# A change to a kernel

A Trainium2 kernel in Tile for eight cores. Each change is traced through the code before it is run; then its result is given, and at the end why.

## The inputs

From the reference program:

~~~python
kernel_name = 'mk_flamingo_gated_d1_seqx_r8_05314f'
~~~

The reference program's inputs, by name, type and shape, before any split over the cores:

~~~text
x: bfloat16 [8, 56, 128]
ctx_1024: bfloat16 [8, 1500, 128]
g_xattn: bfloat16 [1]
g_ffn: bfloat16 [1]
L0_xattn_w_q: bfloat16 [128, 1024]
L0_xattn_w_k: bfloat16 [128, 1024]
L0_xattn_w_v: bfloat16 [128, 1024]
L0_xattn_w_o: bfloat16 [1024, 128]
L0_ffn_router_w: bfloat16 [128, 14]
L0_ffn_rms_w: bfloat16 [14, 128]
L0_ffn_w1: bfloat16 [14, 128, 256]
L0_ffn_w2: bfloat16 [14, 256, 128]
L0_ffn_rms_w_s: bfloat16 [2, 128]
L0_ffn_w1_s: bfloat16 [2, 128, 256]
L0_ffn_w2_s: bfloat16 [2, 256, 128]
~~~

## The kernel

This version passes the check below.

~~~python
import concourse.bass as bass
import concourse.tile as tile
from concourse import mybir
F32 = mybir.dt.float32
BF16 = mybir.dt.bfloat16
ACT = mybir.ActivationFunctionType
ALU = mybir.AluOpType
AX = mybir.AxisListType
ET = mybir.EngineType
T = 56
D = 128
E_R = 14
E_S = 2
EPS_LN = 1e-5
EPS_RMS = 1.1920929e-07
EPS_GATE = 1e-9
def input_shard_spec():
    core = ("core_a", "core_b", "hbm")
    return {"x": (core, None, None), "ctx_1024": (core, None, None)}
def kernel(tc, ins, outs):
    nc = tc.nc
    with nc.allow_low_precision(reason="bf16 operands of matmuls"):
        with tc.sbuf_pool(name="sb", bufs=1) as sb, tc.psum_pool(name="ps", bufs=1) as ps:
            with tc.manual_schedule(engines={ET.PE, ET.Activation, ET.DVE, ET.SP}):
                _body(tc, nc, ins, outs[0], sb, ps)
def _body(tc, nc, ins, out, sb, ps):
    def st(shape, dt, name):
        return sb.tile(shape, dt, name=name)
    V, S, G, PE = nc.vector, nc.scalar, nc.gpsimd, nc.tensor
    x = st([T, D], BF16, "x")
    ctx = st([D, D], BF16, "ctx")
    wq = [st([D, 512], BF16, f"wq{c}") for c in range(2)]
    wk = [st([D, 512], BF16, f"wk{c}") for c in range(2)]
    wv = st([D, 1024], BF16, "wv")
    wo = st([D, 4, 2, D], BF16, "wo")
    w1 = st([D, 16, 256], BF16, "w1")
    w2 = st([D, 16, 256], BF16, "w2")
    rw = st([D, E_R], BF16, "rw")
    W1, W2 = ins["L0_ffn_w1"], ins["L0_ffn_w2"]
    W1S, W2S = ins["L0_ffn_w1_s"], ins["L0_ffn_w2_s"]
    nc.sync.dma_start(out=x[:], in_=ins["x"][0, :, :])
    nc.sync.dma_start(out=ctx[:], in_=ins["ctx_1024"][0, 0:D, :])
    for c in range(2):
        cs = slice(512 * c, 512 * c + 512)
        nc.sync.dma_start(out=wk[c][:], in_=ins["L0_xattn_w_k"][:, cs])
        nc.sync.dma_start(out=wq[c][:], in_=ins["L0_xattn_w_q"][:, cs])
    nc.sync.dma_start(out=wv[:], in_=ins["L0_xattn_w_v"][:, :])
    nc.sync.dma_start(out=wo[:], in_=ins["L0_xattn_w_o"][:, :].rearrange("(c p t) d -> p c t d", p=D, t=2))
    nc.sync.dma_start(out=rw[:], in_=ins["L0_ffn_router_w"][:, :])
    nc.sync.dma_start(out=w1[:, 0:2], in_=W1S[:, :, :].rearrange("e d f -> d e f"))
    for a in (0, 7):
        nc.sync.dma_start(out=w1[:, 2 + a:9 + a], in_=W1[a:a + 7, :, :].rearrange("e d f -> d e f"))
    nc.sync.dma_start(out=w2[:, 0:2], in_=W2S[:, :, :].rearrange("e (p c) d -> p e (c d)", c=2))
    for a in (0, 7):
        nc.sync.dma_start(out=w2[:, 2 + a:9 + a], in_=W2[a:a + 7, :, :].rearrange("e (p c) d -> p e (c d)", c=2))
    S.preload_act_table_set("natural_log_exp_and_others")
    identf = st([D, D], F32, "identf")
    mask = st([D, 2, 64], BF16, "mask")
    rmsw = st([16, D], BF16, "rmsw")
    gb = st([D, 2], BF16, "gb")
    V.memset(mask[:].rearrange("p a b -> p (a b)").bitcast(F32), 0.0)
    with tc.manual_schedule(engines={ET.Pool}):
        G.memset(identf[:], 0.0)
        G.affine_select(out=identf[:], in_=identf[:], compare_op=ALU.not_equal, fill=1.0,
                        base=0, pattern=[[-1, D]], channel_multiplier=1)
        G.affine_select(out=mask[:], in_=mask[:], compare_op=ALU.is_ge, fill=-100.0,
                        base=0, pattern=[[0, 2], [-1, 64]], channel_multiplier=1)
        G.dma_start(out=gb[:, 0:1], in_=ins["g_xattn"][:].unsqueeze(0).to_broadcast([D, 1]))
        G.dma_start(out=gb[:, 1:2], in_=ins["g_ffn"][:].unsqueeze(0).to_broadcast([D, 1]))
        G.dma_start(out=rmsw[0:2, :], in_=ins["L0_ffn_rms_w_s"][:, :])
        G.dma_start(out=rmsw[2:16, :], in_=ins["L0_ffn_rms_w"][:, :])
    warm = st([D, D], BF16, "warm")
    V.memset(warm[:].bitcast(F32), 0.0)
    def keep_warm(dst, n):
        for _ in range(n):
            PE.matmul(dst[:], warm[:], warm[:], start=True, stop=True)
    cst = st([T, 4], F32, "cst")
    e12 = EPS_LN * EPS_RMS / (1.0 + EPS_RMS)
    for j, v in enumerate((EPS_LN, e12, -0.5)):
        V.memset(cst[:, j:j + 1], v)
    eps1, eps12, mhalf = cst[:, 0:1], cst[:, 1:2], cst[:, 2:3]
    bones = st([D, 2], BF16, "bones")
    V.memset(bones[:], 0.0)
    V.memset(bones[0:64, 0:1], 1.0)
    V.memset(bones[64:128, 1:2], 1.0)
    kz = [st([D, 4, T], BF16, f"k{c}") for c in range(2)]
    vt = st([D, 4, 2, 64], BF16, "vt")
    i100 = st([D, 2, 64], BF16, "i100")
    i2 = st([D, T], BF16, "i2")
    r1 = st([D, 1], BF16, "r1")
    rb_ = st([D, 1], BF16, "r2b")
    xc = st([D, D], BF16, "xc")
    xc2 = st([D, D], BF16, "xc2")
    xct = st([D, D], BF16, "xct")
    me = st([D, E_R], BF16, "me")
    for t in (xc, r1, rb_, xc2, xct, me):
        V.memset(t[:], 0.0)
    ident = st([D, D], BF16, "ident")
    V.memset(vt[:, :, :, T:64], 0.0)
    i56f = identf[0:T, 0:T]
    i56 = ident[0:T, 0:T]
    i8 = st([D, T], BF16, "i8")
    V.tensor_scalar(i100[:], identf[:, None, 0:64].to_broadcast([D, 2, 64]), 100.0, None, ALU.mult)
    V.tensor_copy(ident[:], identf[:])
    V.tensor_scalar(i8[:], identf[:, 0:T], 0.125, None, ALU.mult)
    V.tensor_tensor(i2[:], identf[:, 0:T], identf[:, 64:64 + T], ALU.add)
    def stats(src, name):
        s6 = st([T, 6], F32, name + "6")
        mv = st([T, 2], F32, name + "mv")
        V.bn_stats(s6[:], src)
        V.bn_aggr(mv[:], s6[:])
        return mv
    def rsqrt(r, var, eps, name):
        l = st([T, 1], F32, name + "l")
        S.activation(l[:], var, ACT.Ln, bias=eps)
        S.activation(r, l[:], ACT.Exp, scale=-0.5)
    def mtile(shape, dt, name, bufs=2):
        return ps.tile(shape, dt, name=name, tag="m", bufs=bufs)
    sA = [ps.tile([D, 4, T], F32, name=f"s{c}", tag="s", bufs=2) for c in range(2)]
    sT = [ps.tile([D, 4, T], F32, name=f"st{c}", tag="t", bufs=2) for c in range(2)]
    def mask_s(c):
        PE.matmul(sA[c][:], i100[:].rearrange("p a b -> p (a b)"), mask[:, 0:1, 0:T].to_broadcast([D, 4, T]),
                  start=True, stop=False)
    def mask_t(c):
        PE.matmul(sT[c][:], mask[:].rearrange("q a k -> q (a k)"),
                  i100[:, 0:1, 0:T].to_broadcast([D, 4, T]), start=True, stop=False)
    mv1 = stats(x[:], "s1")
    V.tensor_scalar(xc[0:T], x[:], mv1[:, 0:1], None, ALU.subtract)
    fl0 = ps.tile([D, D], F32, name="fl0", tag="p", bufs=2)
    keep_warm(fl0, 9)
    mask_s(0)
    keep_warm(fl0, 4)
    ctp = mtile([D, T], F32, "ctp")
    PE.matmul(ctp[:], ctx[:], ident[:, 0:T], start=True, stop=True)
    rsqrt(r1[0:T], mv1[:, 1:2], eps1, "r1")
    ct = st([D, T], BF16, "ct")
    V.tensor_copy(ct[:], ctp[:])
    keep_warm(fl0, 3)
    xtp = mtile([D, T], F32, "xtp")
    PE.matmul(xtp[:], xc[:], ident[:, 0:T], start=True, stop=True)
    xt = st([D, T], BF16, "xt")
    V.tensor_copy(xt[:], xtp[:])
    mask_t(0)
    rbs = st([D, T], F32, "rbs")
    q = [st([D, 4, T], BF16, f"q{c}") for c in range(2)]
    def proj_k(c):
        kp = ps.tile([D, 4, T], F32, name=f"kp{c}", tag="p", bufs=2)
        for p in range(4):
            PE.matmul(kp[:, p, :], wk[c][:, p * D:(p + 1) * D], ct[:], start=True, stop=True)
        S.copy(kz[c][:], kp[:])
    def proj_q(c):
        qp = ps.tile([D, 4, T], F32, name=f"qp{c}", tag="p", bufs=2)
        for p in range(4):
            PE.matmul(qp[:, p, :], wq[c][:, p * D:(p + 1) * D], xt[:], start=True, stop=True)
        V.tensor_tensor(q[c][:], qp[:], rbs[:, None, :].to_broadcast([D, 4, T]), ALU.mult)
    lo_hi = (slice(0, 64), slice(64, 128))
    rows = (slice(0, T), slice(64, 64 + T))
    def scores(c):
        for p in range(4):
            for a in range(2):
                PE.matmul(sA[c][rows[a], p, :], q[c][lo_hi[a], p, :], kz[c][lo_hi[a], p, :],
                          start=False, stop=(p == 3))
    def scores_t(c):
        for p in range(4):
            for a in range(2):
                PE.matmul(sT[c][rows[a], p, :], kz[c][lo_hi[a], p, :], q[c][lo_hi[a], p, :],
                          start=False, stop=False)
    nm, e, pn = [None] * 2, [None] * 2, [None] * 2
    def negmax(c):
        nm[c] = st([D, 4], BF16, f"nm{c}")
        V.tensor_reduce(nm[c][:], sA[c][:], axis=AX.X, op=ALU.max, negate=True)
    def add_max(c):
        for p in range(4):
            for a in range(2):
                PE.matmul(sT[c][rows[a], p, :], nm[c][rows[a], p:p + 1].to_broadcast([T, T]), i2[rows[a], :],
                          start=False, stop=(p == 3))
    def expo(c):
        e[c] = st([D, 4, T], BF16, f"e{c}")
        S.activation(e[c][:], sT[c][:], ACT.Exp)
    def norm1(c):
        z = mtile([T, 8], F32, f"z{c}")
        for j in range(4):
            PE.matmul(z[:, 2 * j:2 * j + 2], e[c][:, j, :], bones[:], start=True, stop=True)
        r = st([T, 8], BF16, f"r{c}")
        V.reciprocal(r[:], z[:])
        return r
    def norm2(c, r):
        rb = ps.tile([D, 4, T], F32, name=f"rb{c}", tag="s", bufs=2)
        for a in range(2):
            for p in range(4):
                PE.matmul(rb[64 * a:64 * a + 64, p, :], r[:, 2 * p + a:2 * p + a + 1].to_broadcast([T, 64]), i56,
                          start=True, stop=True)
        pn[c] = st([D, 4, T], BF16, f"pn{c}")
        V.tensor_tensor(pn[c][:], e[c][:], rb[:], ALU.mult)
    proj_k(0)
    rbp = mtile([D, T], F32, "rbp")
    PE.matmul(rbp[:], r1[:].to_broadcast([D, D]), i8[:], start=True, stop=True)
    V.tensor_copy(rbs[:], rbp[:])
    flm = mtile([D, D], F32, "flm")
    keep_warm(flm, 1)
    proj_q(0)
    mask_s(1)
    keep_warm(flm, 1)
    mask_t(1)
    proj_k(1)
    proj_q(1)
    scores(0)
    negmax(0)
    scores_t(0)
    vp = ps.tile([D, 4, 2, T], F32, name="vp", tag="p", bufs=2)
    for c in range(4):
        for t in range(2):
            PE.matmul(vp[:, c, t, :], wv[:, 2 * D * c + t:2 * D * (c + 1):2], ct[:], start=True, stop=True)
    S.copy(vt[:, :, :, 0:T], vp[:])
    scores(1)
    negmax(1)
    add_max(0)
    expo(0)
    scores_t(1)
    u = [st([D, 4, D], BF16, f"u{k}") for k in range(2)]
    ups = [ps.tile([D, 4, D], F32, name=f"up{k}", tag="p", bufs=2) for k in range(2)]
    def make_u(cs):
        for c in cs:
            for t in range(2):
                for g in range(4):
                    r32 = slice(32 * g, 32 * g + 32)
                    PE.matmul(ups[g // 2][lo_hi[g % 2], c, :], vt[r32, c, t, :], wo[r32, c, t, :],
                              start=(t == 0), stop=(t == 1), tile_position=(32 * g, 64 * (g % 2)))
    make_u((0, 1))
    add_max(1)
    rr0 = norm1(0)
    expo(1)
    make_u((2, 3))
    for k in range(2):
        S.copy(u[k][:], ups[k][:])
    rr1 = norm1(1)
    norm2(0, rr0)
    norm2(1, rr1)
    rtp = mtile([D, 16], BF16, "rtp")
    PE.transpose(rtp[:], rmsw[:], ident[0:16, 0:16])
    rt = st([D, 16], BF16, "rt")
    S.copy(rt[:], rtp[:])
    rwx = st([D, 16, T], BF16, "rwx")
    G.tensor_copy(rwx[:], rt[:].unsqueeze(2).to_broadcast([D, 16, T]))
    fl3 = ps.tile([D, D], F32, name="fl3", tag="t", bufs=2)
    keep_warm(fl3, 2)
    tg = st([D, 2], F32, "tg")
    eg = st([D, 2], F32, "eg")
    S.activation(eg[:], gb[:], ACT.Exp, scale=2.0)
    V.tensor_scalar(eg[:], eg[:], 1.0, None, ALU.add)
    V.reciprocal(eg[:], eg[:])
    V.tensor_scalar(tg[:], eg[:], -2.0, 1.0, ALU.mult, ALU.add)
    o = ps.tile([T, D], F32, name="o", tag="s", bufs=2)
    for i, p in enumerate((0, 2, 1, 3, 4, 6, 5, 7)):
        PE.matmul(o[:], pn[p // 4][:, p % 4, :], u[p % 2][:, p // 2, :], start=(i == 0), stop=(i == 7))
    x2 = st([T, D], F32, "x2")
    V.scalar_tensor_tensor(x2[:], o[:], tg[0:T, 0:1], x[:], ALU.mult, ALU.add)
    fl4 = ps.tile([D, D], F32, name="fl4", tag="s", bufs=2)
    keep_warm(fl4, 16)
    mv2 = stats(x2[:], "s2")
    V.tensor_scalar(xc2[0:T], x2[:], mv2[:, 0:1], None, ALU.subtract)
    seen = st([D, 1], BF16, "seen")
    V.tensor_copy(seen[:], rwx[:, 0, 0:1])
    rsqrt(rb_[0:T], mv2[:, 1:2], eps12, "r2")
    S.preload_act_table_set("silu_and_others")
    htp = mtile([D, T], F32, "htp")
    PE.matmul(htp[:], xc2[:], ident[:, 0:T], start=True, stop=True)
    va = st([T, 1], F32, "va")
    ra_ = st([T, 1], F32, "r2a")
    G.tensor_tensor(va[:], mv2[:, 1:2], eps1, ALU.add)
    G.tensor_tensor(ra_[:], va[:], mhalf, ALU.pow)
    V.tensor_copy(xct[:, 0:T], htp[:])
    rbp2 = mtile([D, T], F32, "rbp2")
    PE.matmul(rbp2[:], rb_[:].to_broadcast([D, D]), ident[:, 0:T], start=True, stop=True)
    lp = mtile([D, E_R], F32, "lp")
    PE.matmul(lp[:], xct[:], rw[:], start=True, stop=True)
    ys = st([D, 16, T], BF16, "ys")
    ht = st([D, T], BF16, "ht")
    def scale_y(i):
        V.tensor_tensor(ys[:, 4 * i:4 * i + 4, :], ht[:, None, :].to_broadcast([D, 4, T]),
                        rwx[:, 4 * i:4 * i + 4, :], ALU.mult)
    keep_warm(fl4, 6)
    m8 = st([T, 8], F32, "m8")
    mid = st([T, 1], F32, "mid")
    dl = st([T, E_R], F32, "dl")
    sel = st([T, E_R], F32, "sel")
    uu = st([T, E_R], F32, "uu")
    th = st([T, E_R], F32, "th")
    V.tensor_tensor(ht[:], xct[:, 0:T], rbp2[:], ALU.mult)
    V.max(m8[:], lp[0:T])
    scale_y(0)
    V.tensor_scalar(mid[:], m8[:, 0:1], m8[:, 1:2], -0.5, ALU.add, ALU.mult)
    scale_y(1)
    lgm = st([T, E_R], F32, "lgm")
    V.tensor_scalar(lgm[:], lp[0:T], mid[:], ra_[:], ALU.add, ALU.mult)
    V.tensor_scalar(sel[:], lp[0:T], m8[:, 1:2], None, ALU.is_ge)
    S.activation(uu[:], lgm[:], ACT.Tanh)
    V.scalar_tensor_tensor(me[0:T], uu[:], 1.0, sel[:], ALU.add, ALU.mult)
    scale_y(2)
    V.tensor_scalar(dl[:], lp[0:T], m8[:, 0:1], ra_[:], ALU.subtract, ALU.mult)
    scale_y(3)
    hps, hs, hg = [], [], []
    def ffn1(i):
        hp = ps.tile([D, 4, 2, T], F32, name=f"hp{i}", tag="p" if i < 2 else "t", bufs=2)
        for j in range(4):
            for c in range(2):
                PE.matmul(hp[:, j, c, :], w1[:, 4 * i + j, c::2], ys[:, 4 * i + j, :], start=True, stop=True)
        hps.append(hp)
    gs3 = st([D, 4, T], BF16, "gs3")
    gbc = []
    def gates(lo, hi, tag):
        g = ps.tile([D, hi - lo, T], F32, name=f"g{lo}", tag=tag, bufs=2)
        for ex_ in range(lo, hi):
            PE.matmul(g[:, ex_ - lo, :], me[:, ex_ - 2:ex_ - 1].to_broadcast([D, D]), ident[:, 0:T],
                      start=True, stop=True)
        gbc.append(g)
    def silu(i):
        s = st([D, 4, 2, T], BF16, f"hs{i}")
        S.activation(s[:], hps[i][:], ACT.Silu)
        hs.append(s)
    ffn1(0)
    ffn1(1)
    gates(2, 8, "s")
    gates(8, 12, "s")
    ffn1(2)
    ffn1(3)
    silu(0)
    gates(12, 16, "p")
    S.activation(th[:], dl[:], ACT.Tanh, scale=0.5)
    silu(1)
    silu(2)
    S.copy(gs3[:], gbc[2][:])
    silu(3)
    osh = mtile([T, D], F32, "osh")
    for ex_ in range(2):
        for c in range(2):
            PE.matmul(osh[:], hs[0][:, ex_, c, :], w2[:, ex_, c * D:(c + 1) * D],
                      start=(ex_ + c == 0), stop=(ex_ + c == 2))
    dn = st([T, E_R], F32, "dn")
    ex = st([T, E_R], F32, "ex")
    junk = st([T, E_R], F32, "junk")
    zz = st([T, 2], F32, "zz")
    rd = st([T, 1], F32, "rd")
    rn = st([T, 1], F32, "rn")
    xs = st([T, D], F32, "xs")
    def gate(i):
        lo = 2 if i == 0 else 0
        g = st([D, 4, 2, T], BF16, f"hg{i}")
        gsrc = (gbc[0][:, 0:2, :], gbc[0][:, 2:6, :], gbc[1][:], gs3[:])[i]
        V.tensor_tensor(g[:, lo:], hs[i][:, lo:],
                        gsrc.unsqueeze(2).to_broadcast([D, 4 - lo, 2, T]), ALU.mult)
        hg.append(g)
    V.tensor_scalar(dn[:], th[:], -1.0, 1.0, ALU.mult, ALU.add)
    gate(0)
    V.reciprocal(dn[:], dn[:])
    gate(1)
    V.scalar_tensor_tensor(ex[:], th[:], 1.0, dn[:], ALU.add, ALU.mult, accum_out=zz[:, 0:1])
    gate(2)
    V.scalar_tensor_tensor(junk[:], ex[:], 1.0, sel[:], ALU.mult, ALU.mult, accum_out=zz[:, 1:2])
    gate(3)
    V.tensor_scalar(rd[:], zz[:, 0:1], EPS_GATE, zz[:, 1:2], ALU.mult, ALU.add)
    V.tensor_scalar(rn[:], zz[:, 1:2], tg[0:T, 1:2], 0.5, ALU.mult, ALU.mult)
    V.reciprocal(rd[:], rd[:])
    V.scalar_tensor_tensor(xs[:], osh[:], tg[0:T, 1:2], x2[:], ALU.mult, ALU.add)
    V.tensor_scalar(rd[:], rd[:], rn[:], None, ALU.mult)
    oro = mtile([T, D], F32, "oro")
    for ex_ in range(2, 16):
        for c in range(2):
            PE.matmul(oro[:], hg[ex_ // 4][:, ex_ % 4, c, :], w2[:, ex_, c * D:(c + 1) * D],
                      start=(ex_ == 2 and c == 0), stop=(ex_ == 15 and c == 1))
    mine = st([T, D], BF16, "mine")
    V.scalar_tensor_tensor(mine[:], oro[:], rd[:], xs[:], ALU.mult, ALU.add)
    every = st([T // 2, 8, 2, D], BF16, "every")
    with tc.collective(replica_groups=[list(range(8))], shared_outs=[every[:]], sems=1) as cc:
        (recv,) = cc.sems
        inc = 0
        for c in range(2):
            inc += cc.remote_dma_broadcast_einops(every[:, :, c, :], mine[c::2, :], remote_sem=recv,
                                                  repeat="R p f -> S p R f")
        cc.wait_inc(recv, inc, acquire=[every[:]])
    nc.sync.dma_start(out=out[:, :, :].rearrange("r (p c) f -> p r (c f)", c=2),
                      in_=every[:].rearrange("p r c f -> p r (c f)"))
~~~

## The check

Each version is built for the chip and then run in the instruction-level simulator with its race detector on. The run must end, and the outputs must be finite and agree with the reference within bounds. A version can fail by a data race, a semaphore race, a deadlock, NaN or inf, wrong values, a read of memory that it has not written, or a refusal by the build. The simulator fills memory that was never written with NaN and refuses most reads of bytes that still belong to an earlier tile. Tile gives a tile its slot at its first write; tiles of one tag take their slots in the order in which the code first writes them, while other ready work may be reordered; a deadlock over slots is found when the kernel is built. The race detector takes semaphore waits and drains, with what follows from them, as order. Queue order serves between TensorE's matmuls and transposes, except in the row-tile case below; on another engine it does not order a compute instruction's write after an earlier compute instruction's read, whatever the distance. It also counts as data races, when nothing orders them, two engines on one PSUM bank and 32-partition quadrant, reads included; two matmuls from different row tiles of one tiling mode into one bank and quadrant; and two Pool instructions in which different Q7 cores both read or both write the same 16 partitions, the cores being counted from each operand's start partition. A wait on an engine's compute instruction covers its earlier compute instructions. Most reads of SBUF or PSUM bytes last written under another tensor's name are refused, padding included.

## Change 1, to the kernel above

~~~diff
--- before.py
+++ after.py
@@ -58,6 +58,8 @@
     mask = st([D, 2, 64], BF16, "mask")
     rmsw = st([16, D], BF16, "rmsw")
     gb = st([D, 2], BF16, "gb")
+    xd = st([D, D], BF16, "xd")
+    hs = [st([D, 4, 2, 64], BF16, f"hs{i}") for i in range(4)]
     V.memset(mask[:].rearrange("p a b -> p (a b)").bitcast(F32), 0.0)
     with tc.manual_schedule(engines={ET.Pool}):
         G.memset(identf[:], 0.0)
@@ -69,12 +71,17 @@
         G.dma_start(out=gb[:, 1:2], in_=ins["g_ffn"][:].unsqueeze(0).to_broadcast([D, 1]))
         G.dma_start(out=rmsw[0:2, :], in_=ins["L0_ffn_rms_w_s"][:, :])
         G.dma_start(out=rmsw[2:16, :], in_=ins["L0_ffn_rms_w"][:, :])
+        G.memset(xd[:], 0.0)
+        for a in (0, 64):
+            G.dma_start(out=xd[a:a + T, :], in_=ins["x"][0, :, :])
+        for t in hs:
+            G.memset(t[:, :, :, T:64], 0.0)
     warm = st([D, D], BF16, "warm")
     V.memset(warm[:].bitcast(F32), 0.0)
     def keep_warm(dst, n):
         for _ in range(n):
             PE.matmul(dst[:], warm[:], warm[:], start=True, stop=True)
-    cst = st([T, 4], F32, "cst")
+    cst = st([D, 4], F32, "cst")
     e12 = EPS_LN * EPS_RMS / (1.0 + EPS_RMS)
     for j, v in enumerate((EPS_LN, e12, -0.5)):
         V.memset(cst[:, j:j + 1], v)
@@ -91,10 +98,13 @@
     rb_ = st([D, 1], BF16, "r2b")
     xc = st([D, D], BF16, "xc")
     xc2 = st([D, D], BF16, "xc2")
-    xct = st([D, D], BF16, "xct")
-    me = st([D, E_R], BF16, "me")
-    for t in (xc, r1, rb_, xc2, xct, me):
+    xcp = st([D, 192], BF16, "xcp")
+    xct = xcp[:, 64:64 + T]
+    pn = [st([D, 4, 64], BF16, f"pn{c}") for c in range(2)]
+    for t in (xc, r1, rb_, xc2, xcp):
         V.memset(t[:], 0.0)
+    for t in pn:
+        V.memset(t[:, :, T:64], 0.0)
     ident = st([D, D], BF16, "ident")
     V.memset(vt[:, :, :, T:64], 0.0)
     i56f = identf[0:T, 0:T]
@@ -105,8 +115,9 @@
     V.tensor_scalar(i8[:], identf[:, 0:T], 0.125, None, ALU.mult)
     V.tensor_tensor(i2[:], identf[:, 0:T], identf[:, 64:64 + T], ALU.add)
     def stats(src, name):
-        s6 = st([T, 6], F32, name + "6")
-        mv = st([T, 2], F32, name + "mv")
+        n = src.shape[0]
+        s6 = st([n, 6], F32, name + "6")
+        mv = st([n, 2], F32, name + "mv")
         V.bn_stats(s6[:], src)
         V.bn_aggr(mv[:], s6[:])
         return mv
@@ -132,7 +143,7 @@
     keep_warm(fl0, 4)
     ctp = mtile([D, T], F32, "ctp")
     PE.matmul(ctp[:], ctx[:], ident[:, 0:T], start=True, stop=True)
-    rsqrt(r1[0:T], mv1[:, 1:2], eps1, "r1")
+    rsqrt(r1[0:T], mv1[:, 1:2], eps1[0:T], "r1")
     ct = st([D, T], BF16, "ct")
     V.tensor_copy(ct[:], ctp[:])
     keep_warm(fl0, 3)
@@ -165,7 +176,7 @@
             for a in range(2):
                 PE.matmul(sT[c][rows[a], p, :], kz[c][lo_hi[a], p, :], q[c][lo_hi[a], p, :],
                           start=False, stop=False)
-    nm, e, pn = [None] * 2, [None] * 2, [None] * 2
+    nm, e = [None] * 2, [None] * 2
     def negmax(c):
         nm[c] = st([D, 4], BF16, f"nm{c}")
         V.tensor_reduce(nm[c][:], sA[c][:], axis=AX.X, op=ALU.max, negate=True)
@@ -190,8 +201,7 @@
             for p in range(4):
                 PE.matmul(rb[64 * a:64 * a + 64, p, :], r[:, 2 * p + a:2 * p + a + 1].to_broadcast([T, 64]), i56,
                           start=True, stop=True)
-        pn[c] = st([D, 4, T], BF16, f"pn{c}")
-        V.tensor_tensor(pn[c][:], e[c][:], rb[:], ALU.mult)
+        V.tensor_tensor(pn[c][:, :, 0:T], e[c][:], rb[:], ALU.mult)
     proj_k(0)
     rbp = mtile([D, T], F32, "rbp")
     PE.matmul(rbp[:], r1[:].to_broadcast([D, D]), i8[:], start=True, stop=True)
@@ -250,126 +260,131 @@
     V.tensor_scalar(eg[:], eg[:], 1.0, None, ALU.add)
     V.reciprocal(eg[:], eg[:])
     V.tensor_scalar(tg[:], eg[:], -2.0, 1.0, ALU.mult, ALU.add)
-    o = ps.tile([T, D], F32, name="o", tag="s", bufs=2)
+    o = ps.tile([D, D], F32, name="o", tag="s", bufs=2)
     for i, p in enumerate((0, 2, 1, 3, 4, 6, 5, 7)):
-        PE.matmul(o[:], pn[p // 4][:, p % 4, :], u[p % 2][:, p // 2, :], start=(i == 0), stop=(i == 7))
-    x2 = st([T, D], F32, "x2")
-    V.scalar_tensor_tensor(x2[:], o[:], tg[0:T, 0:1], x[:], ALU.mult, ALU.add)
+        for a in range(2):
+            PE.matmul(o[lo_hi[a], :], pn[p // 4][:, p % 4, :], u[p % 2][:, p // 2, :], start=(i == 0), stop=(i == 7))
+    x2 = st([D, D], F32, "x2")
+    rws = st([D, 7, 2], BF16, "rws")
+    for j in range(2):
+        V.tensor_copy(rws[:, :, 1 - j], rw[:].rearrange("p (a b) -> p a b", b=2)[:, :, j])
+    V.scalar_tensor_tensor(x2[:], o[:], tg[:, 0:1], xd[:], ALU.mult, ALU.add)
     fl4 = ps.tile([D, D], F32, name="fl4", tag="s", bufs=2)
     keep_warm(fl4, 16)
     mv2 = stats(x2[:], "s2")
-    V.tensor_scalar(xc2[0:T], x2[:], mv2[:, 0:1], None, ALU.subtract)
+    V.tensor_scalar(xc2[0:T], x2[0:T], mv2[0:T, 0:1], None, ALU.subtract)
     seen = st([D, 1], BF16, "seen")
     V.tensor_copy(seen[:], rwx[:, 0, 0:1])
-    rsqrt(rb_[0:T], mv2[:, 1:2], eps12, "r2")
+    rsqrt(rb_[0:T], mv2[0:T, 1:2], eps12[0:T], "r2")
     S.preload_act_table_set("silu_and_others")
     htp = mtile([D, T], F32, "htp")
     PE.matmul(htp[:], xc2[:], ident[:, 0:T], start=True, stop=True)
-    va = st([T, 1], F32, "va")
-    ra_ = st([T, 1], F32, "r2a")
+    va = st([D, 1], F32, "va")
+    ra_ = st([D, 1], F32, "r2a")
     G.tensor_tensor(va[:], mv2[:, 1:2], eps1, ALU.add)
     G.tensor_tensor(ra_[:], va[:], mhalf, ALU.pow)
-    V.tensor_copy(xct[:, 0:T], htp[:])
+    V.tensor_copy(xct, htp[:])
     rbp2 = mtile([D, T], F32, "rbp2")
     PE.matmul(rbp2[:], rb_[:].to_broadcast([D, D]), ident[:, 0:T], start=True, stop=True)
     lp = mtile([D, E_R], F32, "lp")
-    PE.matmul(lp[:], xct[:], rw[:], start=True, stop=True)
+    PE.matmul(lp[:], xcp[:, 64:192], rw[:], start=True, stop=False)
+    PE.matmul(lp[:], xcp[:, 0:128], rws[:].rearrange("p a b -> p (a b)"), start=False, stop=True)
     ys = st([D, 16, T], BF16, "ys")
     ht = st([D, T], BF16, "ht")
     def scale_y(i):
         V.tensor_tensor(ys[:, 4 * i:4 * i + 4, :], ht[:, None, :].to_broadcast([D, 4, T]),
                         rwx[:, 4 * i:4 * i + 4, :], ALU.mult)
     keep_warm(fl4, 6)
-    m8 = st([T, 8], F32, "m8")
-    mid = st([T, 1], F32, "mid")
-    dl = st([T, E_R], F32, "dl")
-    sel = st([T, E_R], F32, "sel")
-    uu = st([T, E_R], F32, "uu")
-    th = st([T, E_R], F32, "th")
-    V.tensor_tensor(ht[:], xct[:, 0:T], rbp2[:], ALU.mult)
-    V.max(m8[:], lp[0:T])
-    scale_y(0)
-    V.tensor_scalar(mid[:], m8[:, 0:1], m8[:, 1:2], -0.5, ALU.add, ALU.mult)
-    scale_y(1)
-    lgm = st([T, E_R], F32, "lgm")
-    V.tensor_scalar(lgm[:], lp[0:T], mid[:], ra_[:], ALU.add, ALU.mult)
-    V.tensor_scalar(sel[:], lp[0:T], m8[:, 1:2], None, ALU.is_ge)
-    S.activation(uu[:], lgm[:], ACT.Tanh)
-    V.scalar_tensor_tensor(me[0:T], uu[:], 1.0, sel[:], ALU.add, ALU.mult)
-    scale_y(2)
-    V.tensor_scalar(dl[:], lp[0:T], m8[:, 0:1], ra_[:], ALU.subtract, ALU.mult)
-    scale_y(3)
-    hps, hs, hg = [], [], []
+    m8 = st([D, 8], F32, "m8")
+    mid = st([D, 1], F32, "mid")
+    dl = st([D, E_R], F32, "dl")
+    sel = st([D, E_R], F32, "sel")
+    uu = st([D, E_R], F32, "uu")
+    th = st([D, E_R], F32, "th")
+    me = st([D, E_R], F32, "me")
+    lgm = st([D, E_R], F32, "lgm")
+    dn = st([D, E_R], F32, "dn")
+    ex = st([D, E_R], F32, "ex")
+    junk = st([D, E_R], F32, "junk")
+    zz = st([D, 2], F32, "zz")
+    rd = st([D, 1], F32, "rd")
+    rn = st([D, 1], F32, "rn")
+    xs = st([T, D], F32, "xs")
+    hps = []
     def ffn1(i):
         hp = ps.tile([D, 4, 2, T], F32, name=f"hp{i}", tag="p" if i < 2 else "t", bufs=2)
         for j in range(4):
             for c in range(2):
                 PE.matmul(hp[:, j, c, :], w1[:, 4 * i + j, c::2], ys[:, 4 * i + j, :], start=True, stop=True)
         hps.append(hp)
-    gs3 = st([D, 4, T], BF16, "gs3")
-    gbc = []
-    def gates(lo, hi, tag):
-        g = ps.tile([D, hi - lo, T], F32, name=f"g{lo}", tag=tag, bufs=2)
-        for ex_ in range(lo, hi):
-            PE.matmul(g[:, ex_ - lo, :], me[:, ex_ - 2:ex_ - 1].to_broadcast([D, D]), ident[:, 0:T],
-                      start=True, stop=True)
-        gbc.append(g)
     def silu(i):
-        s = st([D, 4, 2, T], BF16, f"hs{i}")
-        S.activation(s[:], hps[i][:], ACT.Silu)
-        hs.append(s)
-    ffn1(0)
-    ffn1(1)
-    gates(2, 8, "s")
-    gates(8, 12, "s")
-    ffn1(2)
-    ffn1(3)
+        S.activation(hs[i][:, :, :, 0:T], hps[i][:], ACT.Silu)
+    def slot(dst, k):
+        for c in range(2):
+            for a in range(2):
+                ex_ = 2 * k + a
+                PE.matmul(dst[lo_hi[a], :], hs[ex_ // 4][:, ex_ % 4, c, :], w2[:, ex_, c * D:(c + 1) * D],
+                          start=(c == 0), stop=(c == 1))
+    oro = mtile([T, D], F32, "oro")
+    def add_slot(src, k):
+        PE.matmul(oro[:], i2[:], src, start=(k == 1), stop=(k == 7))
+    pr = [st([D, 2, D], BF16, f"pr{i}") for i in range(4)]
+    V.tensor_tensor(ht[:], xct, rbp2[:], ALU.mult)
+    scale_y(0)
+    V.max(m8[:], lp[:])
+    scale_y(1)
+    V.tensor_scalar(mid[:], m8[:, 0:1], m8[:, 1:2], -0.5, ALU.add, ALU.mult)
+    scale_y(2)
+    V.tensor_scalar(lgm[:], lp[:], mid[:], ra_[:], ALU.add, ALU.mult)
+    scale_y(3)
+    V.tensor_scalar(sel[:], lp[:], m8[:, 1:2], None, ALU.is_ge)
+    V.tensor_scalar(dl[:], lp[:], m8[:, 0:1], ra_[:], ALU.subtract, ALU.mult)
+    for i in range(4):
+        ffn1(i)
     silu(0)
-    gates(12, 16, "p")
+    S.activation(uu[:], lgm[:], ACT.Tanh)
+    silu(1)
     S.activation(th[:], dl[:], ACT.Tanh, scale=0.5)
-    silu(1)
     silu(2)
-    S.copy(gs3[:], gbc[2][:])
     silu(3)
-    osh = mtile([T, D], F32, "osh")
+    V.scalar_tensor_tensor(me[:], uu[:], 1.0, sel[:], ALU.add, ALU.mult)
+    y = [ps.tile([D, 2, D], F32, name=f"y{i}", tag="s" if i < 2 else "p", bufs=2) for i in range(4)]
+    ylast = ps.tile([D, D], F32, name="ylast", tag="t", bufs=2)
+    slot(y[0][:, 0, :], 1)
     for ex_ in range(2):
         for c in range(2):
-            PE.matmul(osh[:], hs[0][:, ex_, c, :], w2[:, ex_, c * D:(c + 1) * D],
+            PE.matmul(y[0][0:64, 1, :], hs[0][:, ex_, c, :], w2[:, ex_, c * D:(c + 1) * D],
                       start=(ex_ + c == 0), stop=(ex_ + c == 2))
-    dn = st([T, E_R], F32, "dn")
-    ex = st([T, E_R], F32, "ex")
-    junk = st([T, E_R], F32, "junk")
-    zz = st([T, 2], F32, "zz")
-    rd = st([T, 1], F32, "rd")
-    rn = st([T, 1], F32, "rn")
-    xs = st([T, D], F32, "xs")
-    def gate(i):
-        lo = 2 if i == 0 else 0
-        g = st([D, 4, 2, T], BF16, f"hg{i}")
-        gsrc = (gbc[0][:, 0:2, :], gbc[0][:, 2:6, :], gbc[1][:], gs3[:])[i]
-        V.tensor_tensor(g[:, lo:], hs[i][:, lo:],
-                        gsrc.unsqueeze(2).to_broadcast([D, 4 - lo, 2, T]), ALU.mult)
-        hg.append(g)
+    def gate(dst, src, k, n):
+        V.tensor_tensor(dst, src, me[:, 2 * k - 2:2 * (k + n - 1) - 1:2].unsqueeze(2).to_broadcast([D, n, D]), ALU.mult)
+    for i in (1, 2):
+        for a in range(2):
+            slot(y[i][:, a, :], 2 * i + a)
+        if i == 1:
+            add_slot(pr[0][:, 0, :], 1)
+        else:
+            for a in range(2):
+                add_slot(pr[1][:, a, :], 2 + a)
+    slot(y[3][:, 0, :], 6)
+    slot(ylast[:], 7)
+    for k in range(4, 8):
+        add_slot(pr[k // 2][:, k % 2, :], k)
+    gate(pr[0][:, 0:1, :], y[0][:, 0:1, :], 1, 1)
     V.tensor_scalar(dn[:], th[:], -1.0, 1.0, ALU.mult, ALU.add)
-    gate(0)
+    V.scalar_tensor_tensor(xs[:], y[0][0:T, 1, :], tg[0:T, 1:2], x2[0:T], ALU.mult, ALU.add)
     V.reciprocal(dn[:], dn[:])
-    gate(1)
+    gate(pr[1][:], y[1][:], 2, 2)
     V.scalar_tensor_tensor(ex[:], th[:], 1.0, dn[:], ALU.add, ALU.mult, accum_out=zz[:, 0:1])
-    gate(2)
+    gate(pr[2][:], y[2][:], 4, 2)
     V.scalar_tensor_tensor(junk[:], ex[:], 1.0, sel[:], ALU.mult, ALU.mult, accum_out=zz[:, 1:2])
-    gate(3)
+    gate(pr[3][:, 0:1, :], y[3][:, 0:1, :], 6, 1)
+    S.activation(pr[3][:, 1, :], ylast[:], ACT.Copy, scale=me[:, 12:13])
     V.tensor_scalar(rd[:], zz[:, 0:1], EPS_GATE, zz[:, 1:2], ALU.mult, ALU.add)
-    V.tensor_scalar(rn[:], zz[:, 1:2], tg[0:T, 1:2], 0.5, ALU.mult, ALU.mult)
+    V.tensor_scalar(rn[:], zz[:, 1:2], tg[:, 1:2], 0.5, ALU.mult, ALU.mult)
     V.reciprocal(rd[:], rd[:])
-    V.scalar_tensor_tensor(xs[:], osh[:], tg[0:T, 1:2], x2[:], ALU.mult, ALU.add)
     V.tensor_scalar(rd[:], rd[:], rn[:], None, ALU.mult)
-    oro = mtile([T, D], F32, "oro")
-    for ex_ in range(2, 16):
-        for c in range(2):
-            PE.matmul(oro[:], hg[ex_ // 4][:, ex_ % 4, c, :], w2[:, ex_, c * D:(c + 1) * D],
-                      start=(ex_ == 2 and c == 0), stop=(ex_ == 15 and c == 1))
     mine = st([T, D], BF16, "mine")
-    V.scalar_tensor_tensor(mine[:], oro[:], rd[:], xs[:], ALU.mult, ALU.add)
+    V.scalar_tensor_tensor(mine[:], oro[:], rd[0:T], xs[:], ALU.mult, ALU.add)
     every = st([T // 2, 8, 2, D], BF16, "every")
     with tc.collective(replica_groups=[list(range(8))], shared_outs=[every[:]], sems=1) as cc:
         (recv,) = cc.sems
~~~

### Trace

1. The diff, in order.
- New Pool-written tiles: `xd` [128,128] (zeroed, then `x` loaded at rows 0 and 64) and `hs[0..3]` with their columns `T:64` zeroed.
- `cst` grows to 128 rows; `xct` becomes a view of `xcp` [128,192]; `pn[c]` gains zeroed columns 56..63; the bf16 `me` and its memset go.
- `stats` takes its row count from the source; the `rsqrt` calls are sliced to T.
- `norm2` writes `pn[c][:, :, 0:T]`.
- `o`, `x2`, `lp` and the router statistics cover 128 rows, the upper half duplicating the tokens; `rws` holds `rw` with pair columns swapped.
- The `gates` matmuls and old `gate` go. `slot` puts two experts on two partition halves, `gate` scales `y` into `pr`, and `add_slot` folds `pr` through `i2` into `oro`.
- PSUM tags: `y0,y1` on "s", `y2,y3` on "p", `ylast` on "t", `oro` on "m".

2. Padding of the duplicated rows. Can NaN enter at rows 56..63 or 120..127? `G.memset(xd[:], 0.0)` precedes the two loads of 56 rows, so the `xd` padding is 0. `V.memset(t[:, :, T:64], 0.0)` makes the `pn` padding 0, so `o` there is 0 and `x2` is 0. Variance is 0, and `ra_` is about (1.2e-12)^-0.5, roughly 9e5, which is finite. These rows stay clean.

3. `o` matmuls. `o[lo_hi[a], :]` with a [128,64] stationary operand writes 64 partitions, two quadrants per half. The two halves interleave with `start=(i == 0)` in each. By the Trainium skill's PSUM page, `first_mm` clears the bank's bits only on the quadrants written, so the halves do not disturb each other. The operands span all 128 rows, so no separate row tiles arise.

4. Router logits. `xcp[:, 64:192]` puts tokens at output rows 0..55; `xcp[:, 0:128]` puts them at rows 64..119. Everything else in `xcp` was zeroed. The first matmul has `start=True, stop=False`, the second `start=False`; both name all 128 rows of `lp`. The sum adds zero in the other half. `rws[:, :, 1 - j]` receives column `j` of each pair, so in the upper half column 2k-2 holds expert 2k+1's logit. `V.max` and the sums over experts do not depend on column order. Padding rows have `lp` = 0: `mid` = 0, `sel` = 1, tanh(0) = 0, `dn` = 1, and every reciprocal is finite.

5. `gate` indices. k=1, n=1: `me[:, 0:1:2]`, one column. k=2, n=2: `me[:, 2:5:2]`, columns 2 and 4. k=4, n=2: `me[:, 6:9:2]`, columns 6 and 8. k=6, n=1: `me[:, 10:11:2]`; `ylast` uses `me[:, 12:13]`. These match slots 1..7. Each vector instruction has one PSUM tensor input, so the operand form is legal.

6. `slot`. k=1 takes experts 2 and 3, k=7 takes 14 and 15. `hs[ex_ // 4][:, ex_ % 4, c, :]` is 64 columns: 56 from `silu`, 8 from the Pool memset under the same name. The two halves are in different quadrants, and each accumulation has c=0 as start and c=1 as stop. In `y[0]` slot 1 finishes before the shared experts start in the same bank, so clearing bits there loses no open sum.

7. PSUM tags. On "m" the run is htp, rbp2, lp, oro; `oro` follows rbp2's slot, whose reader is the `ht` multiply. On "s" y0,y1 follow `o` and `fl4`; on "p" y2,y3 follow hp0,hp1; on "t" `ylast` follows hp2. Earlier readers are all traced before. No cycle comes from these tags.

8. Who writes `pr` before `add_slot` reads it? The allocation `pr = [st([D, 2, D], BF16, ...)]` writes nothing, and no memset covers it. Tracing the code in order:
- `for i in (1, 2)`, i=1: four matmuls per `slot(y[1][:, a, :], 2 + a)`, then `add_slot(pr[0][:, 0, :], 1)`, a matmul with `pr[0]` as moving operand.
- i=2: slots 4 and 5, then `add_slot(pr[1][:, 0, :], 2)` and `add_slot(pr[1][:, 1, :], 3)`.
- then slots 6 and 7, then `for k in range(4, 8): add_slot(pr[k // 2][:, k % 2, :], k)`.
- only after that comes `gate(pr[0][:, 0:1, :], y[0][:, 0:1, :], 1, 1)`, the first write of any `pr`; `pr[1]`, `pr[2]`, `pr[3]` follow later still, and `pr[3][:, 1, :]` comes last from the scalar engine.

9. Could the framework deliver the later write to the earlier read? Dependencies come from the access history as instructions are traced. At the time of `add_slot` the history of `pr[0]` is empty, so no wait on `gate` is made. The later `gate` is recorded as a write after a read, which makes the vector engine wait for the matmul, the reverse of what the arithmetic needs. TensorE is under `manual_schedule` and keeps the printed order, so the seven `add_slot` matmuls run with no gated data.

10. How does that appear? Slots are given at the first write, so these reads name a tile that nothing has written. If the build lets them through, the bytes are fresh NaN or an earlier owner's bytes; either is a read of unwritten memory. A refusal or a stuck slot at the build is the other way to stop, but the cause is the same read.

11. Remaining places. `xs` reads `y[0][0:T, 1, :]` after its matmuls; `rn` and `rd` cover 128 rows with `tg` of 128 rows; `mine` uses `rd[0:T]`. All are written before they are read.

12. Forecast: padding, router permutation, accumulation bits and tags hold, while all seven `add_slot` reads of `pr` precede every write of `pr` on any schedule. The kernel is expected to fail by a read of memory that was never written.

Verdict before the run: it reads memory that it has not written, or goes out of bounds (chance of passing: 4 in 100).

### Result

The version read memory that it had not written, or went out of bounds.

~~~text
concourse.bass_interp.WorkerFailure: Worker process crashed during simulation: 1 (exit code 1), 2 (exit code 1), 3 (exit code 1), 4 (exit code 1), 5 (exit code 1), 6 (exit code 1), 7 (exit code 1), 8 (exit code 1)
Worker 1 raised RuntimeError: Attempt to read data for sbuf tensor pr0_509 (id: 88) accessed memory that's uninitialized
(The other workers' errors are in this exception's `raised`, and on stderr.)
~~~

## Trying a fix

Step 8 found this fault. The uninitialized `pr0_509` is `pr[0]`, read by `add_slot(pr[0][:, 0, :], 1)` before its first `gate`; 509 and id 88 are labels. All seven folds need their gated writes traced first, so `pr[1]` to `pr[3]` are mended too.

~~~diff
--- before.py
+++ after.py
@@ -358,4 +358,8 @@
     def gate(dst, src, k, n):
         V.tensor_tensor(dst, src, me[:, 2 * k - 2:2 * (k + n - 1) - 1:2].unsqueeze(2).to_broadcast([D, n, D]), ALU.mult)
+    gate(pr[0][:, 0:1, :], y[0][:, 0:1, :], 1, 1)
+    V.tensor_scalar(dn[:], th[:], -1.0, 1.0, ALU.mult, ALU.add)
+    V.scalar_tensor_tensor(xs[:], y[0][0:T, 1, :], tg[0:T, 1:2], x2[0:T], ALU.mult, ALU.add)
+    V.reciprocal(dn[:], dn[:])
     for i in (1, 2):
         for a in range(2):
@@ -363,4 +367,5 @@
         if i == 1:
             add_slot(pr[0][:, 0, :], 1)
+            gate(pr[1][:], y[1][:], 2, 2)
         else:
             for a in range(2):
@@ -368,11 +373,5 @@
     slot(y[3][:, 0, :], 6)
     slot(ylast[:], 7)
-    for k in range(4, 8):
-        add_slot(pr[k // 2][:, k % 2, :], k)
-    gate(pr[0][:, 0:1, :], y[0][:, 0:1, :], 1, 1)
-    V.tensor_scalar(dn[:], th[:], -1.0, 1.0, ALU.mult, ALU.add)
-    V.scalar_tensor_tensor(xs[:], y[0][0:T, 1, :], tg[0:T, 1:2], x2[0:T], ALU.mult, ALU.add)
-    V.reciprocal(dn[:], dn[:])
-    gate(pr[1][:], y[1][:], 2, 2)
+    slot_end = 8
     V.scalar_tensor_tensor(ex[:], th[:], 1.0, dn[:], ALU.add, ALU.mult, accum_out=zz[:, 0:1])
     gate(pr[2][:], y[2][:], 4, 2)
@@ -380,4 +379,6 @@
     gate(pr[3][:, 0:1, :], y[3][:, 0:1, :], 6, 1)
     S.activation(pr[3][:, 1, :], ylast[:], ACT.Copy, scale=me[:, 12:13])
+    for k in range(4, slot_end):
+        add_slot(pr[k // 2][:, k % 2, :], k)
     V.tensor_scalar(rd[:], zz[:, 0:1], EPS_GATE, zz[:, 1:2], ALU.mult, ALU.add)
     V.tensor_scalar(rn[:], zz[:, 1:2], tg[:, 1:2], 0.5, ALU.mult, ALU.mult)
~~~

Each `gate` or the `ACT.Copy` is now traced after the slots it reads and before the `add_slot` that reads its `pr` columns, so Tile makes TensorE wait. The order within TensorE and within VectorE is unchanged, and no tile or PSUM slot is added. The seven folds form one `oro` group, opened at k=1 and closed at k=7. The remaining risk is a fault in the values or the tail that the first read hid; it looks small. Chance of passing: 88 in 100.

The patched version passed the check.

The run confirms the order of each `gate` or copy, then its `add_slot`; the patched version was not run on a chip. It cures the fault: every fold now waits for its products. TensorE and VectorE each keep the order of the change, so no part of it is given up. Moving all seven `add_slot` calls below the last write would also do. No hunk was tested alone, and the name `slot_end` is needless.

## Why change 1 failed

By Tile's dependency tracking, a read waits only for writes already traced; a write traced later waits for the read instead. Before the change the `oro` loop stood below all four `gate` calls, so each `hg` tile had its write traced first.

On hardware the values would be wrong too (not run): by the code, `oro` would sum leftover SBUF bytes instead of gated expert outputs.

The trace in hindsight. Steps 8 and 9 decided it, and both hold. The result settles step 10's open branch: the build let the read through, and the simulator refused it. The passing run bears out step 12's forecast that padding, permutation, accumulation bits and tags hold, as far as the check tests them.

One false step. Step 2 says that on the padding rows `ra_` is "about (1.2e-12)^-0.5, roughly 9e5". `ra_` is the power -0.5 of `va`, and `G.tensor_tensor(va[:], mv2[:, 1:2], eps1, ALU.add)` adds `eps1`, which is 1e-5, so with variance 0 it is about 316. The 1.2e-12 is `e12`, which only `rsqrt(rb_[0:T], mv2[0:T, 1:2], eps12[0:T], "r2")` uses, on rows 0 to 55. The value is finite either way, so the step's conclusion stands. Step 7's order on "m" holds: seven tiles (ctp, xtp, rbp, flm, z0, z1, rtp) come before, so htp is the eighth, rbp2 the ninth, lp the tenth and oro the eleventh, and with `bufs=2` in turn oro follows rbp2.

To carry over. When a change moves a read or a write, on any engine, check that each write whose data a read needs stands before that read in the traced code, since Tile makes a read wait only for a write already traced.
